# A change to a kernel

A Trainium2 kernel in raw Bass. Each change is traced through the code before it is run; then its result is given, and at the end why.

## The inputs

The reference program's inputs, by name, type and shape:

~~~text
x: float32 [3125, 128]
src: int32 [103125]
dst: int32 [103125]
edge_attr_64: float32 [103125, 64]
L0_gnn_W1: float32 [128, 128]
L0_gnn_b1: float32 [128]
L0_gnn_W2: float32 [128, 128]
L0_gnn_b2: float32 [128]
L1_gnn_W: float32 [128, 128]
L1_gnn_att: float32 [4, 32]
L2_gnn_gamma: float32 [128]
L2_gnn_beta: float32 [128]
L2_gnn_Wl: float32 [128, 256]
L2_gnn_bl: float32 [256]
L2_gnn_Wr: float32 [128, 256]
L2_gnn_br: float32 [256]
L2_gnn_att: float32 [2, 128]
L2_gnn_res_W: float32 [128, 128]
L2_gnn_bias: float32 [128]
L3_gnn_k2f_W: float32 [64, 128]
L3_gnn_Wi: float32 [128, 128]
L3_gnn_bi: float32 [128]
L3_gnn_Wj: float32 [128, 128]
L3_gnn_bj: float32 [128]
L3_gnn_res_int_W1: float32 [3, 128, 128]
L3_gnn_res_int_b1: float32 [3, 128]
L3_gnn_res_int_W2: float32 [3, 128, 128]
L3_gnn_res_int_b2: float32 [3, 128]
L3_gnn_dense_W: float32 [128, 128]
L3_gnn_dense_b: float32 [128]
L3_gnn_u: float32 [128]
L3_gnn_res_at_W1: float32 [2, 128, 128]
L3_gnn_res_at_b1: float32 [2, 128]
L3_gnn_res_at_W2: float32 [2, 128, 128]
L3_gnn_res_at_b2: float32 [2, 128]
~~~

## The kernel

This version passes the check below. Parts that the changes do not touch are left out, as marked.

~~~python
import math
from contextlib import ExitStack
import numpy as np
import concourse.bass as bass
from concourse import mybir
ALU = mybir.AluOpType
ACT = mybir.ActivationFunctionType
AX = mybir.AxisListType
F32 = mybir.dt.float32
I32 = mybir.dt.int32
BF16 = mybir.dt.bfloat16
FP16 = mybir.dt.float16
P = 128
F = 128
# ... lines 15 to 18 left out
SUB = 4
TILE = P * SUB
SENT = SUB - 1
RING = 4
DEEP = 6
# ... lines 24 to 41 left out
class Tile:
    def __init__(self, t, slot, rounds):
        self.t, self.slot, self.rounds = t, slot, rounds
        self.two = slot % 2
def over_tiles(eng, tiles, stages, head=1, ring=RING):
    full = tiles // ring
    def step(s_round, s_slot, static):
        for lag, stage in stages:
            slot = (s_slot - lag) % ring
            rounds = s_round if s_slot >= lag else s_round - 1
            t = rounds * ring + slot
            if not static or 0 <= t < tiles:
                stage(Tile(t, slot, rounds))
    for s in range(head * ring):
        step(s // ring, s % ring, True)
    with eng.Fori(head, full) as i:
        for s in range(ring):
            step(i, s, False)
    for s in range(full * ring, tiles + max(lag for lag, _ in stages)):
        step(s // ring, s % ring, True)
def wait_count(eng, sem, count):
    if not isinstance(count, int) or count > 0:
        eng.wait_ge(sem, count)
# ... lines 65 to 69 left out
        self.tiles = ins["src_flat"].shape[0]
# ... lines 71 to 73 left out
class Heads:
    def __init__(self, k, layer, heads, stride, tiles):
        self.heads, self.stride, self.cells = heads, stride, heads * stride
        self.lanes = self.cells if layer == 1 else 2 * self.cells
        self.zs = 1 if layer == 1 else heads
        self.att = [k.sb(f"att_cells{layer}_{h}", [F, self.cells]) for h in range(self.zs)]
# ... lines 80 to 82 left out
        self.partial = k.partial[:, 0:self.zs * tiles * WIN].rearrange("p (z t n) -> p z t n", z=self.zs, n=WIN)
# ... lines 84 to 118 left out
def load_everything(k):
    nc, ins = k.nc, k.ins
    B, T, N = k.blocks, k.tiles, k.n_nodes
    k.bank = [k.ctx.enter_context(nc.psum_tensor(f"bank{i}", [P, CHUNK], F32)) for i in range(BANKS)]
# ... lines 123 to 129 left out
    k.scores = k.partial[:, N:N + 4 * T * SUB]
# ... lines 131 to 135 left out
    k.src_low, k.src_high, k.cell = (k.scores[:, i * nq:(i + 1) * nq] for i in range(3))
    k.src_i = k.scores[:, 3 * nq:4 * nq].bitcast(I32)
# ... lines 138 to 155 left out
    k.rows = k.wide[:, :, :].rearrange("p a n -> p (a n)")[:, 0:T * WIN]
# ... lines 157 to 170 left out
    k.ident = k.sb("ident", [P, P])
# ... lines 172 to 206 left out
    k.attr = [rows[:, 0:2 * P] for rows in k.edge_rows]
# ... lines 208 to 215 left out
    k.sums = [nc.dram_tensor(f"sums{j}", [N + P, F], F32).ap() for j in range(SENT)]
# ... lines 217 to 221 left out
    matrices, rows, columns = (k.sb(name, [P, ins[name].shape[1]]) for name in ("matrices", "rows", "columns"))
    k.w = {}
    for packed, names in ((early_matrices, k.names["early_matrices"]), (early_rows, k.names["early_rows"]),
                          (matrices, k.names["matrices"]), (rows, k.names["rows"]), (columns, k.names["columns"])):
# ... lines 226 to 233 left out
    k.late_loads = [(early_matrices, ins["early_matrices"]),
                    (early_rows, ins["early_rows"].to_broadcast([P, ins["early_rows"].shape[1]])),
                    (matrices[:, :], ins["matrices"]),
                    (rows[:, :], ins["rows"].to_broadcast([P, ins["rows"].shape[1]]))]
# ... lines 238 to 242 left out
    with Stage(k, "setup") as st:
        loaded, made, flat = st.sem("loaded"), st.sem("made"), st.sem("flat")
        cast = st.sem("cast")
        with st.block() as block:
# ... lines 247 to 253 left out
            def _(pool):
# ... lines 255 to 257 left out
                pool.memset(k.ident[:, :], 0.0)
# ... lines 259 to 274 left out
                pool.affine_select(out=k.ident[:, :], in_=k.ident[:, :], compare_op=ALU.not_equal, fill=1.0,
# ... lines 276 to 381 left out
def turn_locals(k, pe, lo):
    pe.wait_ge(lo.local, 1)
    for b, at, n in local_blocks(k):
        pe.transpose(k.bank[b][0:n, 0:P], k.local[:, at:at + n], k.ident[:, :]).then_inc(lo.turned, 1)
# ... lines 386 to 436 left out
def project(k, name, src, jobs, clears=(), residual=None, late=(), fetch=()):
# ... lines 438 to 441 left out
    U, S = len(units), RING
    split = J - 1
    held = k.wide[:, :, :].rearrange("p a n -> p (a n)")
# ... lines 445 to 449 left out
    def rows(u, i):
        n = columns(u)
        kept = held[:, u * CHUNK:u * CHUNK + n] if jobs[i].table is not None else flat(u % S)[:, 0:n]
        return kept.rearrange("p (b f) -> p b f", f=width)
# ... lines 454 to 461 left out
    with Stage(k, name) as st:
# ... lines 463 to 468 left out
        with st.block() as block:
# ... lines 470 to 485 left out
            def _(dve):
                for n in range(U + 2):
                    if n < U:
                        for i, job in enumerate(jobs):
# ... lines 490 to 493 left out
                            if job.bias is None:
                                dve.tensor_copy(rows(n, i), got).then_inc(taken, 1)
                            else:
                                dve.tensor_tensor(rows(n, i), got, job.bias.unsqueeze(1).to_broadcast(
# ... lines 498 to 512 left out
            def _(act):
                for n in range(U + 2):
                    if n < U:
                        act.wait_ge(taken, n * J + split + 1)
                        wait_count(act, stored[n % S], 16 * (n // S))
                        act.copy(piece(n)[:, :, 0, :], rows(n, split)).then_inc(rounded[0], 1)
# ... lines 519 to 530 left out
            def _(pool):
                for ap, value in clears:
                    pool.memset(ap, value).then_inc(pool_cleared, 1)
                for n in range(U):
                    pool.wait_ge(rounded[0], n + 1)
                    wait_count(pool, rounded[2], n + 1 - S)
                    pool.tensor_tensor(rest(n), rows(n, split), piece(n)[:, :, 0, :], ALU.subtract).then_inc(cut1, 1)
# ... lines 538 to 545 left out
            def _(sp):
                def store_rows(u):
                    lo, hi = units[u]
                    for i, job in enumerate(jobs):
                        if job.table is not None:
                            sp.wait_ge(taken, u * J + i + 1)
                            sp.dma_start(job.table[lo * P:hi * P, :].rearrange("(b p) f -> p b f", p=P),
                                         rows(u, i)).then_inc(kept, 16)
# ... lines 554 to 569 left out
def split_rows(k, name, rows, rest, parts, late=(), clears=()):
    width = rows.shape[1] // k.blocks
# ... lines 572 to 575 left out
    with Stage(k, name) as st:
        rounded, left = ([st.sem(f"rounded{c}") for c in range(PARTS)],
                         [st.sem(f"left{c}") for c in range(PARTS - 1)])
        with st.block() as block:
            @block.scalar
            def _(act):
                for g in range(G):
                    act.copy(cut(parts[0], g), cut(rows, g)).then_inc(rounded[0], 1)
# ... lines 584 to 588 left out
            def _(dve):
                for c in range(PARTS - 1):
                    for g in range(G):
# ... lines 592 to 594 left out
                        dve.tensor_tensor(cut(rest, g), cut(rows if c == 0 else rest, g), cut(parts[c], g),
# ... lines 596 to 603 left out
def normalise(k, name, src, dst, relu=False, weigh=None, turned=None, func=None, scale=1.0, bias=0.0, total=None):
# ... lines 605 to 610 left out
    apart, both, spread_in, var, root, offset = (room[:, (6 + i) * B:(7 + i) * B] for i in range(6))
# ... lines 612 to 618 left out
    with Stage(k, name) as st:
# ... lines 620 to 624 left out
        with st.block() as block:
# ... lines 626 to 706 left out
            def _(pe):
                if turned is not None:
                    for g in range(G):
# ... lines 710 to 714 left out
                        for b in range(at.start, at.stop):
                            mm = pe.transpose(k.bank[g][:, (b - at.start) * P:(b - at.start + 1) * P], dst[:, b, :],
                                              k.ident[:, :])
# ... lines 718 to 721 left out
def gather(k, pool, table, g, gathers_begun, rows_loaded, t):
    pool.sem_inc(gathers_begun, 1)
    for j in range(SUB):
        mine = k.sources[:, t.t * SUB + j:t.t * SUB + j + 1]
        pool.indirect_dma_start(out=g[:, j, :], out_offset=None, in_=table,
                                in_offset=bass.IndirectOffsetOnAxis(ap=mine, axis=0)
                                ).then_inc(rows_loaded[t.slot][j], 16)
def gather_sems(st, ring=RING):
    rows_loaded = [[st.pool_dma_sem(f"rows_loaded{i}_{j}") for j in range(SUB)] for i in range(ring)]
    return st.sem("gathers_begun"), rows_loaded
def window_base(k, eng, t):
    return eng.value_load(k.base_i[0:1, bass.ds(t.t, 1)], min_val=0, max_val=k.n_nodes - WIN)
def repeated(k, one_pass, rows=False):
    reset_windows(k)
    with k.nc.Fori(0, k.passes):
        if not rows:
# ... lines 738 to 740 left out
def count_degrees(k):
# ... lines 742 to 744 left out
    held = k.acc[:, :, :].rearrange("p a n -> p (a n)").bitcast(FP16)
    more = k.h[:, :, :].rearrange("p b f -> p (b f)").bitcast(FP16)
    room = held.shape[1] // (T * SUB)
    same = [(held if w < room else more)[:, w % room * T * SUB:(w % room + 1) * T * SUB] for w in range(W)]
# ... lines 749 to 890 left out
def over_groups(eng, tiles, lags, body):
# ... lines 892 to 898 left out
    head = ceil_div(deepest + 2, 2)
    for g in range(2 * head):
        body(*[static(g - lag) for lag in lags])
    with eng.Fori(head, full // 2) as pair:
# ... lines 903 to 948 left out
def cell_one_hots(k, dve, slot, t, first_low=0, cell=None):
# ... lines 950 to 979 left out
def add_windows(k, pool, kept, adds_begun, added, g):
    pool.wait_ge(kept, g.g + 1)
    pool.sem_inc(adds_begun, 1)
# ... lines 983 to 1098 left out
def sum_counted(k, parts):
    def one_pass():
        T, again = k.tiles, k.counts[1][:, 0, :]
        with Stage(k, "counted") as st:
# ... lines 1103 to 1111 left out
            def tile(n):
                return k.nc.s_assert_within(n + T - k.rebuild, 0, T - 1,
                                            skip_runtime_bounds_check_because="fewer rounds than what is rebuilt")
            with st.block() as block:
                @block.sync
                def _(sp):
                    sp.sem_inc(free, 1)
                    for landed in begun[0:2]:
                        sp.sem_inc(landed, 16)
# ... lines 1121 to 1124 left out
                    with sp.Fori(0, k.rebuild) as n:
# ... lines 1126 to 1132 left out
                        sp.sem_inc(free, 1)
                        sp.wait_ge(begun[1], n * 16 + 32)
                        sp.sem_inc(rounds_done, 1)
                    sp.sem_inc(second_there, 1)
                    load_third(2)
                    def load(now):
                        if now is None:
                            return
                        if first(now):
                            sp.sem_inc(loaded[0], 16)
# ... lines 1143 to 1160 left out
                def _(pe):
# ... lines 1162 to 1165 left out
                    def sums(now):
# ... lines 1167 to 1178 left out
                    over_groups(pe, k.tiles, (0,), sums)
# ... lines 1180 to 1196 left out
    repeated(k, one_pass, rows=True)
def half_rounds(t):
    return t.rounds * 2 + (1 if t.slot >= 2 else 0)
def load_pair(k, sp, table, ends, pairs, windows, dst_loaded, win_loaded, pair):
# ... lines 1201 to 1204 left out
    for i, at in enumerate(ends):
        slot = 2 * pair.slot + i
        sp.dma_start(windows[slot][0:WROWS, 0:width],
                     table[bass.ds(at, WIN), :, :].rearrange("n c f -> (n c) f")).then_inc(win_loaded[slot], 16)
def load_window(k, sp, table, at, dst_loaded, win_loaded, t):
# ... lines 1210 to 1212 left out
    sp.dma_start(k.window[t.slot][0:WROWS, 0:width],
                 table[bass.ds(at, WIN), :, :].rearrange("n c f -> (n c) f")).then_inc(win_loaded[t.slot], 16)
# ... lines 1215 to 1217 left out
def scatter_filtered(k, table):
# ... lines 1219 to 1224 left out
    def one_pass():
        load_sources(k)
        with Stage(k, "filt") as st:
            loads_begun = st.sem("loads_begun")
            dst_loaded = [st.sem(f"dst_loaded{i}") for i in range(RING)]
            win_loaded = [st.sem(f"win_loaded{i}") for i in range(RING)]
# ... lines 1231 to 1249 left out
            with st.block() as block:
                @block.sync
                def _(sp):
                    def loads(t):
                        at = window_base(k, sp, t)
                        wait_count(sp, rows_ready, t.t + 1 - RING)
                        sp.sem_inc(loads_begun, 1)
                        load_window(k, sp, table, at, dst_loaded, win_loaded, t)
# ... lines 1258 to 1262 left out
                        sp.sem_inc(loads_begun, 1)
# ... lines 1264 to 1266 left out
                    over_tiles(sp, k.tiles, [(0, loads)])
                @block.tensor
                def _(pe):
                    def rows(t):
                        pe.wait_ge(onehot_t_ready, t.t + 1)
                        pe.wait_ge(win_loaded[t.slot], (t.rounds + 1) * 16)
                        wait_count(pe, msg_ready, t.t)
                        pe.sem_inc(products_begun, 1)
                        for j in range(SUB):
                            mm = pe.matmul(rows_bank[:, j * F:(j + 1) * F],
                                           k.onehot_t[t.two][:, j * P:(j + 1) * P],
                                           k.window[t.slot][:, 0:F], start=True, stop=True)
                        mm.then_inc(rows_ready, 1)
                    def filters(t):
                        pe.wait_ge(attr_loaded[t.two], (half_rounds(t) + 1) * 16)
                        pe.wait_ge(copied, t.t + 1)
                        pe.sem_inc(products_begun, 1)
# ... lines 1284 to 1287 left out
                    def dense(t, c):
                        first = isinstance(t.t, int) and t.t == 0 and c == 0
                        for b in range(full):
                            pe.matmul(k.bank[b][:, :], k.split[t.two][:, c, :],
                                      k.source_hot[t.two][:, b * CHUNK:(b + 1) * CHUNK], start=first,
                                      stop=c == PARTS - 1, skip_group_check=True)
                    def dense_front(t):
                        pe.wait_ge(hot_ready, t.t + 1)
                        pe.wait_ge(mid_ready, t.t + 1)
                        pe.sem_inc(products_begun, 1)
                        dense(t, 0)
                        dense(t, 1)
                    def dense_back(t):
                        pe.wait_ge(low_ready, t.t + 1)
                        pe.sem_inc(products_begun, 1)
                        dense(t, 2)
                        wait_count(pe, out_ready, t.t)
                        pe.sem_inc(products_begun, 1)
# ... lines 1306 to 1311 left out
                        pe.sem_inc(products_begun, 1)
# ... lines 1313 to 1316 left out
                    over_tiles(pe, k.tiles, [(1, filters), (2, dense_front), (0, rows), (2, dense_back)])
                @block.scalar
                def _(act):
# ... lines 1320 to 1336 left out
                    over_tiles(act, k.tiles, [(1, split), (0, copy_rows), (2, copy_out)])
                @block.vector
                def _(dve):
                    def onehots(t):
                        wait_count(dve, rows_ready, t.t - 1)
                        dve.wait_ge(dst_loaded[t.slot], (t.rounds + 1) * 16)
# ... lines 1343 to 1391 left out
                    over_tiles(dve, k.tiles, [(1, messages), (0, onehots), (1, source_hots), (1, places),
# ... lines 1393 to 1401 left out
                def _(pool):
                    def scatter(t):
                        pool.wait_ge(out_ready, t.t + 1)
                        pool.wait_ge(row_ready, t.t + 1)
                        for j in range(SENT):
                            wait_count(pool, scattered[1 - t.two][j], (half_rounds(t) + t.two) * 16)
                            pool.sem_inc(begun, 1)
                            pool.indirect_dma_start(
                                out=k.sums[j], out_offset=bass.IndirectOffsetOnAxis(
# ... lines 1411 to 1413 left out
                    over_tiles(pool, k.tiles, [(2, scatter)])
# ... lines 1415 to 1417 left out
    repeated(k, one_pass, rows=True)
# ... lines 1419 to 1427 left out
class RunningMerge:
# ... lines 1429 to 1438 left out
    def of(self, t, behind):
        g = t.rounds - behind
# ... lines 1441 to 1443 left out
    def turn_least(self, pe, part, bank):
        pe.wait_ge(self.step, self.at(part, 1))
        return pe.transpose(bank[0:1, 320:320 + self.cells], self.k.small[0:self.cells, 3:4],
                            self.k.ident[0:self.cells, 0:self.cells])
# ... lines 1448 to 1473 left out
    def take_best(self, dve, bank):
# ... lines 1475 to 1479 left out
        dve.tensor_tensor(k.small[0:heads, 12:12 + heads], change[0:heads, :], k.ident[0:heads, 0:heads],
# ... lines 1481 to 1488 left out
    def spread_columns(self, dve, part):
        k, cells, n = self.k, self.cells, part.size
        dve.wait_ge(self.raised, part.g + 1)
        sums, factors = part.columns(k.weight_sum[0:cells, :]), part.columns(k.factor)
        place = self.a.place[:, :].unsqueeze(1).to_broadcast([cells, n, WIN])
        dve.tensor_tensor(sums, sums, factors, ALU.mult).then_inc(self.step, 1)
# ... lines 1495 to 1497 left out
        dve.tensor_tensor(k.sum_cells[:, 0:n * WIN].rearrange("p (t n) -> p t n", n=WIN),
                          sums.unsqueeze(2).to_broadcast([cells, n, WIN]), place, ALU.mult).then_inc(self.step, 1)
    def scale_piece(self, dve, part, i, bank):
        lo, hi = part.piece(i)
        tiles = bass.ds(part.first + lo, hi - lo)
# ... lines 1503 to 1520 left out
    def rescale(self, act, part, i):
# ... lines 1522 to 1526 left out
        sums = k.acc[lanes, i // 2, lo:lo + half]
        act.mul(sums, sums, factor).then_inc(self.rescaled, 1)
# ... lines 1529 to 1624 left out
        self.raise_change(act, last)
        self.rescale(act, last, 2)
        self.rescale(act, last, 3)
def attend(k, name, a, table, table_dst):
    gat = a.zs > 1
    width = F * a.zs
    cells, heads, stride = a.cells, a.heads, a.stride
    ring, held = (DEEP + 2, DEEP + 2) if gat else (2 * DEEP, DEEP)
    pairs = [pair[:, :] for pair in k.dst_pair] + ([k.more_pair] if gat else [])
    windows = [window[:, :] for window in k.window] + (k.more_windows if gat else [])
    places = [hot[:, :] for hot in k.onehot_t] + [k.more_places if gat else k.zact[0][:, 1, :].bitcast(BF16)[:, 0:TILE]]
    def rows(t):
        if gat:
            return (k.g + k.more_g)[t.slot]
        both = k.g[t.slot // 2][:, :, :].rearrange("p j f -> p (j f)")
        return both[:, t.slot % 2 * TILE:(t.slot % 2 + 1) * TILE].rearrange("p (j f) -> p j f", f=F)
    def window(t):
        return windows[t.slot % held]
    def place_row(t):
        pair = pairs[t.slot % held // 2]
        return pair[:, t.two * TILE:(t.two + 1) * TILE]
    def place_hot(t):
        return places[t.slot % len(places)]
    def held_rounds(t):
        return t.rounds * (ring // held) + t.slot // held
    def lanes(t):
        first = t.two * cells if gat else 0
        return slice(first, first + cells)
    def z_bank(t, h):
        return k.bank[h * 2 + t.two]
    def score_bank(t):
        return k.bank[4 if gat else 2 + t.two][lanes(t), :]
    def weight_bank(t):
        return k.bank[5 if gat else 4 + t.two][:, 0:SUB * cells]
    def merge_bank(t):
        return k.bank[4 + t.two][:, :]
    def sum_bank(t):
        return k.bank[6][0:cells, 0:F] if gat else k.bank[6 + t.two][:, 0:cells]
    def turned_bank(t):
        return k.bank[7][:, 0:cells]
    def own_cells(h):
        return slice(h * stride, (h + 1) * stride)
    def top_bank(t):
        return k.bank[6][cells:cells + heads, 0:WIN]
    def weights(t):
        return k.edge_rows[t.two][:, 0:SUB * cells].rearrange("p (j c) -> p j c", c=cells)
    def raised(t):
        return k.raised[t.two][lanes(t), :]
    with Stage(k, name) as st:
        gathers_begun, rows_loaded = gather_sems(st, ring)
        loads_begun, scores_begun, turns_begun = st.sem("loads_begun"), st.sem("scores_begun"), st.sem("turns_begun")
        dst_loaded = [st.sem(f"dst_loaded{i}") for i in range(held // 2)]
        win_loaded = [st.sem(f"win_loaded{i}") for i in range(held)]
        onehot_t_ready, z_ready, slope_ready, act_ready = (st.sem("onehot_t_ready"), st.sem("z_ready"),
                                                           st.sem("slope_ready"), st.sem("act_ready"))
        score_ready, top_found, top_ready = st.sem("score_ready"), st.sem("top_found"), st.sem("top_ready")
        raised_ready, turned, weight_ready = st.sem("raised_ready"), st.sem("turned"), st.sem("weight_ready")
        sums_ready, kept = st.sem("sums_ready"), st.sem("kept")
        copied, sums_turned = st.sem("copied"), st.sem("sums_turned")
        cells_ready, top_turned, top_kept, best = (st.sem("cells_ready"), st.sem("top_turned"),
                                                   st.sem("top_kept"), st.sem("best"))
        lo = Locals(st)
        merge = None if gat else RunningMerge(k, st)
        with st.block() as block:
            @block.sync
            def _(sp):
                store_locals(k, sp, lo)
                sp.wait_ge(lo.limited, 1)
                def loads(pair):
                    ends = window_bases(k, sp, pair.t * 2, 2)
                    wait_count(sp, z_ready, pair.t * 2 + 2 - held)
                    sp.sem_inc(loads_begun, 1)
                    load_pair(k, sp, table_dst, ends, pairs, windows, dst_loaded, win_loaded, pair)
                over_tiles(sp, k.tiles // 2, [(0, loads)], head=2, ring=held // 2)
            @block.gpsimd
            def _(pool):
                for n in range(k.tiles):
                    t = Tile(n, n % ring, n // ring)
                    wait_count(pool, sums_ready, n + 1 - ring)
                    gather(k, pool, table, rows(t), gathers_begun, rows_loaded, t)
# ... lines 1705 to 1726 stand in the diff
                    pe.matmul(score_bank(t), a.far[:, :], place_hot(t)[0:HROWS, :], start=True, stop=gat,
                              skip_group_check=gat)
                    pe.wait_ge(act_ready, t.t + 1)
                    if gat:
                        for h in range(heads):
                            mm = pe.matmul(score_bank(t)[own_cells(h), :], a.att[h][:, own_cells(h)],
                                           k.zact[t.two][:, h, :], start=False, stop=True, skip_group_check=True)
                    else:
                        mm = pe.matmul(score_bank(t), a.att[0][:, :], k.zact[t.two][:, 0, :], start=False, stop=True)
                    mm.then_inc(score_ready, 1)
                def turn(t):
                    pe.wait_ge(raised_ready, t.t + 1)
                    wait_count(pe, weight_ready, t.t if gat else t.t - 1)
                    pe.sem_inc(turns_begun, 1)
                    if merge:
                        merge.beside_turn(pe, t, merge_bank(t))
                    for j in range(SUB):
                        mm = pe.transpose(weight_bank(t)[:, j * cells:(j + 1) * cells],
                                          raised(t)[:, j * P:(j + 1) * P], k.ident[lanes(t), lanes(t)])
                    mm.then_inc(turned, 1)
                def turn_top(t):
                    pe.wait_ge(cells_ready, t.t + 1)
                    wait_count(pe, best, t.t)
                    wait_count(pe, top_kept, t.t)
                    pe.sem_inc(turns_begun, 1)
                    pe.matmul(top_bank(t), a.own[lanes(t), :], k.top_cells[lanes(t), :], start=True,
                              stop=True).then_inc(top_turned, 1)
                def sums(t):
                    pe.wait_ge(weight_ready, t.t + 1)
                    wait_count(pe, copied if gat else kept, t.t if gat else t.t - 1)
                    if merge:
                        merge.finish_spreads(pe, t)
                    g = rows(t)
                    if gat:
                        for j in range(SUB):
                            for h in range(heads):
                                mm = pe.matmul(sum_bank(t)[own_cells(h), :], weights(t)[:, j, own_cells(h)],
                                               g[:, j, h * F:(h + 1) * F], start=(j == 0), stop=(j == SUB - 1))
                    else:
                        for j in range(SUB):
                            mm = pe.matmul(sum_bank(t), g[:, j, :], weights(t)[:, j, :], start=(j == 0),
                                           stop=(j == SUB - 1))
                    mm.then_inc(sums_ready, 1)
                def turn_sums(t):
                    pe.wait_ge(copied, t.t + 1)
                    wait_count(pe, kept, t.t)
                    pe.sem_inc(turns_begun, 1)
                    pe.transpose(turned_bank(t), k.tile_rows[t.two][:, :],
                                 k.ident[0:cells, 0:cells]).then_inc(sums_turned, 1)
                if gat:
# ... lines 1777 to 1783 stand in the diff
                copy_locals(k, act, lo)
                def activate(t):
                    act.wait_ge(z_ready, t.t + 1)
                    wait_count(act, score_ready, t.t - 1)
                    if gat:
                        for h in range(a.zs):
                            act.mul(k.zact[t.two][:, h, :], z_bank(t, h)[:, :], 0.2).then_inc(slope_ready, 1)
                    else:
                        act.activation(k.zact[t.two][:, 0, :], z_bank(t, 0)[:, :], ACT.Tanh).then_inc(act_ready, 1)
                def raise_scores(t):
                    act.wait_ge(top_ready, t.t + 1)
                    wait_count(act, turned, t.t - 1)
                    act.activation(raised(t), score_bank(t), ACT.Exp, bias=k.neg_top[lanes(t), bass.ds(t.t, 1)],
                                   accum_out=k.weight_sum[lanes(t), bass.ds(t.t, 1)]).then_inc(raised_ready, 1)
                def copy_sums(t):
                    act.wait_ge(sums_ready, t.t + 1)
                    wait_count(act, sums_turned, t.t - 1)
                    act.copy(k.tile_rows[t.two][:, :], sum_bank(t)).then_inc(copied, 1)
                def keep_sums(t):
                    act.wait_ge(sums_ready, t.t + 1)
                    c = F // heads
                    for h in range(heads):
                        m = act.copy(a.partial[h * c:(h + 1) * c, 0, bass.ds(t.t, 1), :].rearrange(
                            "p t n -> p (t n)"),
                            sum_bank(t)[h * c:(h + 1) * c, h * stride:h * stride + WIN])
                    m.then_inc(kept, 1)
                def merge_steps(t):
                    merge.beside_keeping(act, t)
                if gat:
                    over_tiles(act, k.tiles, [(3, raise_scores), (1, activate), (5, copy_sums)], ring=ring)
                else:
                    over_tiles(act, k.tiles, [(3, raise_scores), (1, activate), (5, keep_sums),
                                              (5, merge_steps)], head=3, ring=ring)
                    merge.tail_raise(act)
            @block.vector
            def _(dve):
                place(k, dve, lo)
                dve.wait_ge(lo.limited, 1)
                if merge:
                    dve.wait_ge(lo.turned, len(local_blocks(k)))
                    dve.memset(k.partial[:, k.tiles * WIN:2 * k.tiles * WIN], 0.0)
                def onehots(t):
                    wait_count(dve, score_ready, t.t + 1 - len(places))
                    dve.wait_ge(dst_loaded[t.slot % held // 2], (held_rounds(t) + 1) * 16)
                    make_onehot_t(k, dve, place_row(t), place_hot(t)).then_inc(onehot_t_ready, 1)
                def leaky(t):
                    for h in range(a.zs):
                        dve.wait_ge(slope_ready, t.t * a.zs + h + 1)
                        za = k.zact[t.two][:, h, :]
                        m = dve.tensor_tensor(za, za, z_bank(t, h)[:, :], ALU.max)
                    m.then_inc(act_ready, 1)
                def tops(t):
                    dve.wait_ge(score_ready, t.t + 1)
                    raw = k.neg_raw[lanes(t), t.two:t.two + 1]
                    dve.tensor_reduce(raw, score_bank(t), AX.X, ALU.max, negate=True).then_inc(top_found, 1)
                    dve.wait_ge(top_found, t.t + 1)
                    dve.tensor_scalar(k.neg_top[lanes(t), bass.ds(t.t, 1)], raw, NEAR, None,
                                      ALU.min).then_inc(top_ready, 1)
                    if gat:
                        wait_count(dve, top_turned, t.t - 1)
                        dve.wait_ge(top_ready, t.t + 1)
                        dve.tensor_scalar(k.top_cells[lanes(t), :], a.place[lanes(t), :],
                                          k.neg_top[lanes(t), bass.ds(t.t, 1)], -1.0, ALU.mult,
                                          ALU.mult).then_inc(cells_ready, 1)
                def edge_weights(t):
                    dve.wait_ge(turned, t.t + 1)
                    if merge:
                        if t.slot == 9 and (not isinstance(t.rounds, int) or t.rounds > 0):
                            dve.wait_ge(kept, t.rounds * ring)
                        merge.read_turn(dve, t, merge_bank(t))
                    wait_count(dve, sums_ready, t.t - 1)
                    dve.tensor_copy(k.edge_rows[t.two][:, 0:SUB * cells], weight_bank(t)).then_inc(weight_ready, 1)
                    if merge:
                        merge.behind_turn(dve, t)
                def best_of_nodes(t):
                    at = window_base(k, dve, t)
                    dve.wait_ge(top_turned, t.t + 1)
                    dve.tensor_copy(k.rows[0:heads, bass.ds(t.t * WIN, WIN)], top_bank(t)).then_inc(top_kept, 1)
                    wait_count(dve, best, t.t)
                    m = k.node_top[:, bass.ds(at, WIN)]
# ... lines 1864 to 1869 left out
                if gat:
                    over_tiles(dve, k.tiles, [(3, tops), (0, onehots), (6, keep_sums), (1, leaky),
                                              (4, best_of_nodes), (4, edge_weights)], ring=ring)
                else:
                    over_tiles(dve, k.tiles, [(0, onehots), (3, tops), (4, edge_weights)], head=3, ring=ring)
# ... lines 1875 to 1882 left out
def merge_gat(k):
    a, heads, cells = k.soft2, HEADS2, k.soft2.cells
    flat = k.rows[0:heads, :]
    half = GROUP // 2
    with Stage(k, "gatm") as st:
# ... lines 1888 to 1899 left out
        def lower_and_add(eng, now, past, first, last, lowered, add):
# ... lines 1901 to 1915 left out
            if now is not None and lo == hi:
                eng.sem_inc(lowered, 1)
        with st.block() as block:
            @block.vector
            def _(dve):
                def spread_and_add(now, past):
# ... lines 1922 to 1934 left out
                    if past is not None:
                        dve.wait_ge(scaled, past.g + 1)
                        dve.sem_inc(adds_begun, 1)
# ... lines 1938 to 1970 left out
            def _(pool):
                def rows(now, past):
                    if past is not None:
                        pool.wait_ge(rows_ready, past.g + 1)
                    def add(i, at):
                        wait_count(pool, rows_added, past.t + i)
                        z = k.node_sum[:, bass.ds(at, WIN)]
                        pool.tensor_tensor(z, z, kept_rows(past)[:, i * WIN:(i + 1) * WIN],
                                           ALU.add).then_inc(rows_added, 1)
                    lower_and_add(pool, now, past, half, GROUP, lowered[1], add)
                over_groups(pool, k.tiles, (0, 2), rows)
                pool.wait_ge(rows_added, k.tiles)
def divide_additive(k):
# ... lines 1984 to 1986 left out
    with Stage(k, "div1") as st:
        sums_turned, step, ready, taken = st.sem("sums_turned"), st.sem("step"), st.sem("ready"), st.sem("taken")
        finished = st.sem("finished")
        with st.block() as block:
            @block.tensor
            def _(pe):
                for b in range(B):
                    mm = pe.transpose(k.bank[7][:, b * heads:(b + 1) * heads], k.acc[0:heads, 1, b * P:(b + 1) * P],
                                      k.ident[0:heads, 0:heads])
                mm.then_inc(sums_turned, 1)
                for i, (lo, hi) in enumerate(cs):
                    for b in range(lo // P, hi // P):
                        mm = pe.transpose(k.bank[i][:, b * P - lo:(b + 1) * P - lo], k.acc[:, 0, b * P:(b + 1) * P],
                                          k.ident[:, :])
# ... lines 2001 to 2028 left out
def divide_gat(k):
# ... lines 2030 to 2033 left out
    with Stage(k, "div2") as st:
        sums_turned, step, ready = st.sem("sums_turned"), st.sem("step"), st.sem("ready")
        divided, summed, headed, finished = st.sem("divided"), st.sem("summed"), st.sem("headed"), st.sem("finished")
        with st.block() as block:
            @block.tensor
            def _(pe):
                for b in range(B):
                    mm = pe.transpose(k.bank[7][:, b * heads:(b + 1) * heads], k.node_sum[:, b * P:(b + 1) * P],
                                      k.ident[k.sum_lanes, k.sum_lanes])
                mm.then_inc(sums_turned, 1)
                for i, (lo, hi) in enumerate(cs):
                    wait_count(pe, divided, i - 1)
                    wait_count(pe, headed, i - 1)
                    for n, src in enumerate(srcs):
                        for b in range(lo // P, hi // P):
                            mm = pe.transpose(k.bank[n * 2 + i % 2][:, b * P - lo:(b + 1) * P - lo],
                                              src[:, b * P:(b + 1) * P], k.ident[:, :])
# ... lines 2051 to 2093 left out
def gcn_layer(k):
# ... lines 2095 to 2102 left out
    clears = [(table[0:N, :].rearrange("(b p) f -> p b f", p=P), zeros.unsqueeze(1).to_broadcast([P, B, F]), k.zeroed)
              for table in k.sums] + [(table[N:N + P, :], zeros, k.zeroed) for table in k.sums]
# ... lines 2105 to 2110 left out
def first_convolution(k, parts):
    units = [(lo // P, hi // P) for lo, hi in chunks(k.n_nodes)]
    U = len(units)
    rows, room, sums = k.wide[:, 0, :], k.wide[:, 1, :], k.acc[:, 0, :]
# ... lines 2115 to 2120 left out
    with Stage(k, "conv1") as st:
# ... lines 2122 to 2125 left out
        with st.block() as block:
            @block.tensor
            def _(pe):
                def products(u):
                    wait_count(pe, shifted, u + 1 - 4)
                    for i, b in enumerate(range(*units[u])):
                        mm = pe.matmul(product_bank(u)[:, i * P:(i + 1) * P], sums[:, b * P:(b + 1) * P],
                                       k.w["L0_gnn_W1"][:, :], start=True, stop=True)
                    mm.then_inc(product_ready, 1)
                def turns(u):
                    pe.wait_ge(scaled, u + 1)
                    wait_count(pe, kept, u + 1 - 4)
                    for i, b in enumerate(range(*units[u])):
                        mm = pe.transpose(turned_bank(u)[:, i * P:(i + 1) * P], rows[:, b * P:(b + 1) * P],
                                          k.ident[:, :])
# ... lines 2141 to 2147 left out
            def _(dve):
# ... lines 2149 to 2156 left out
                def scale(u):
                    dve.wait_ge(shifted, u + 1)
                    lo, hi = units[u]
                    dve.scalar_tensor_tensor(
                        out=columns(rows, u).rearrange("p (b f) -> p b f", f=F),
# ... lines 2162 to 2168 left out
            def _(act):
                def keep(u):
                    act.wait_ge(turned, u + 1)
                    act.copy(columns(sums, u), turned_bank(u)[:, 0:(units[u][1] - units[u][0]) * P]).then_inc(kept, 1)
                for n in range(U + 3):
                    if n < U:
                        act.wait_ge(scaled, n + 1)
                        act.copy(columns(parts[0], n), columns(rows, n)).then_inc(rounded[0], 1)
# ... lines 2177 to 2184 left out
            def _(pool):
                for n in range(U + 1):
                    if n < U:
                        pool.wait_ge(rounded[0], n + 1)
                        pool.tensor_tensor(columns(room, n), columns(rows, n), columns(parts[0], n),
# ... lines 2190 to 2199 left out
def second_convolution(k):
# ... lines 2201 to 2204 left out
    logits, sums = k.wide[:, 0, :].rearrange("p (b f) -> p b f", f=F), k.acc[:, 0, :]
    top, total, inverse = k.stat, k.stat2, k.inverse[:, 0:k.blocks]
    with Stage(k, "conv2") as st:
# ... lines 2208 to 2210 left out
        with st.block() as block:
            @block.tensor
            def _(pe):
                for u, (lo, hi) in enumerate(units):
                    for b in range(lo, hi):
                        mm = pe.matmul(k.bank[u][:, (b - lo) * P:(b - lo + 1) * P], sums[:, b * P:(b + 1) * P],
# ... lines 2217 to 2269 left out
def additive_layer(k):
# ... lines 2271 to 2275 left out
    repeated(k, one_pass, rows=True)
    divide_additive(k)
def gat_layer(k):
# ... lines 2279 to 2290 left out
    repeated(k, one_pass, rows=True)
# ... lines 2292 to 2431 left out
def load_sources(k):
    B, nq = k.blocks, k.tiles * SUB
    k.src_f = k.scores[:, nq:2 * nq]
    k.src_c = k.scores[:, 2 * nq:3 * nq]
    k.earlier = k.fb[:, 0:SENT * P].rearrange("p (j e) -> p j e", e=P)
    N = k.n_nodes
# ... lines 2438 to 2465 left out
def collect_sums(k):
    B, units = k.blocks, [(lo // P, hi // P) for lo, hi in chunks(k.n_nodes)]
    held = [k.wide[:, 0, :], k.wide[:, 1, :], k.acc[:, 1, :]]
# ... lines 2469 to 2471 left out
    with Stage(k, "coll") as st:
        loaded = [[st.sem(f"loaded{u}_{n}") for n in range(SENT)] for u in range(len(units))]
        turned, added = st.sem("turned"), st.sem("added")
        with st.block() as block:
            @block.sync
            def _(sp):
                for u, (lo, hi) in enumerate(units):
                    for n, table in enumerate(k.sums):
                        sp.dma_start(strip(held[n], lo, hi), table[0:k.n_nodes, :].rearrange(
                            "(p b) f -> p b f", b=B)[:, lo:hi, :]).then_inc(loaded[u][n], 16)
            @block.tensor
            def _(pe):
                for u, (lo, hi) in enumerate(units):
                    for n in range(SENT):
                        pe.wait_ge(loaded[u][n], 16)
                        for b in range(lo, hi):
                            mm = pe.matmul(k.bank[u][:, (b - lo) * P:(b - lo + 1) * P], strip(held[n], lo, hi)[:, b - lo, :],
                                           k.ident[:, :], start=n == 0 and b == lo, stop=n == SENT - 1,
                                           skip_group_check=True)
# ... lines 2491 to 2517 left out
def store_nodes(k):
    n, units = k.out.shape[0], [(lo // P, hi // P) for lo, hi in chunks(k.n_nodes)]
    full = n // P
    with Stage(k, "out") as st:
        turned, added, stored = st.sem("turned"), st.sem("added"), st.sem("stored")
        with st.block() as block:
            @block.tensor
            def _(pe):
                for u, (lo, hi) in enumerate(units):
                    for b in range(lo, hi):
                        mm = pe.transpose(k.bank[u][:, (b - lo) * P:(b - lo + 1) * P], k.fa[:, b * P:(b + 1) * P],
                                          k.ident[:, :])
# ... lines 2530 to 2562 left out
def kernel(**inputs):
# ... lines 2564 to 2571 left out
    blocks, tiles = ceil_div(n, P), ceil_div(n_edges, 2 * TILE) * 2
# ... lines 2573 to 2593 left out
    packs = {
# ... lines 2595 to 2599 left out
        "rows": [(name, arrays[name].reshape(1, -1)) for name in ("L2_gnn_bl", "L2_gnn_br", "L3_gnn_bj")],
# ... lines 2601 to 2611 left out
    ins = {name: nc.dram_tensor(f"in_{name}", a.shape, _mybir.dt.from_np(a.dtype), kind="ExternalInput").ap()
# ... lines 2613 to 2617 left out
~~~

## The check

Each version is built for the chip and then run in the instruction-level simulator with its race detector on. The run must end, and the outputs must be finite and agree with the reference within bounds. A version can fail by a data race, a semaphore race, a deadlock, NaN or inf, wrong values, a read of memory that it has not written, or a refusal by the build. The simulator fills memory that was never written with NaN and refuses most reads of bytes that still belong to an earlier tile.

## Change 1, to the kernel above

~~~diff
--- before.py
+++ after.py
@@ -1705,22 +1705,36 @@
             @block.tensor
             def _(pe):
                 turn_locals(k, pe, lo)
-                def features(t):
+                def turn_rows(t, j):
+                    g = rows(t)
+                    pe.wait_ge(rows_loaded[t.slot][j], (t.rounds + 1) * 16)
+                    for h in range(a.zs):
+                        pe.matmul(z_bank(t, h)[:, j * P:(j + 1) * P], g[:, j, h * F:(h + 1) * F],
+                                  k.ident[:, :], is_transpose=True, start=(j == 0), stop=False,
+                                  skip_group_check=True)
+                def features_begin(t):
+                    wait_count(pe, act_ready, t.t - 1)
+                    pe.sem_inc(turns_begun, 1)
+                    turn_rows(t, 0)
+                def features_second(t):
+                    turn_rows(t, 1)
+                def features_third(t):
+                    turn_rows(t, 2)
+                def features_end(t):
                     pe.wait_ge(win_loaded[t.slot % held], (held_rounds(t) + 1) * 16)
                     pe.wait_ge(onehot_t_ready, t.t + 1)
-                    wait_count(pe, act_ready, t.t - 1)
-                    g = rows(t)
-                    for j in range(SUB):
-                        pe.wait_ge(rows_loaded[t.slot][j], (t.rounds + 1) * 16)
-                        for h in range(a.zs):
-                            pe.matmul(z_bank(t, h)[:, j * P:(j + 1) * P], g[:, j, h * F:(h + 1) * F],
-                                      k.ident[:, :], is_transpose=True, start=(j == 0), stop=False,
-                                      skip_group_check=True)
+                    pe.sem_inc(turns_begun, 1)
+                    turn_rows(t, 3)
                     for h in range(a.zs):
                         mm = pe.matmul(z_bank(t, h)[:, :], window(t)[0:WROWS, h * F:(h + 1) * F],
                                        place_hot(t)[0:WROWS, :], start=False, stop=True,
                                        skip_group_check=True)
                     mm.then_inc(z_ready, 1)
+                def features(t):
+                    features_begin(t)
+                    features_second(t)
+                    features_third(t)
+                    features_end(t)
                 def scores(t):
                     wait_count(pe, raised_ready, t.t - 1)
                     pe.sem_inc(scores_begun, 1)
@@ -1777,7 +1791,8 @@
                     over_tiles(pe, k.tiles, [(3, scores), (1, features), (6, turn_sums), (4, turn_top), (4, turn),
                                              (5, sums)], ring=ring)
                 else:
-                    over_tiles(pe, k.tiles, [(3, scores), (1, features), (4, turn), (5, sums)], head=3, ring=ring)
+                    over_tiles(pe, k.tiles, [(1, features_begin), (3, scores), (1, features_second), (4, turn),
+                                             (1, features_third), (5, sums), (1, features_end)], head=3, ring=ring)
                     merge.tail_turns(pe)
             @block.scalar
             def _(act):
~~~

### Trace

1. The diff, hunk by hunk.
 - `turn_rows(t, j)`: new helper. It waits on `rows_loaded[t.slot][j]`, then transposes `g[:, j, ...]` into columns `j*P:(j+1)*P` of `z_bank(t, h)`.
 - `features_begin`: the `act_ready` wait, a new increment of `turns_begun`, and piece 0.
 - `features_second`, `features_third`: pieces 1 and 2.
 - `features_end`: the `win_loaded` and `onehot_t_ready` waits, a `turns_begun` increment, piece 3, the window matmul and `z_ready`.
 - `features`: the four in sequence, kept for the gat branch.
 - The non-gat `over_tiles` list on the tensor engine: the four pieces interleaved with `scores`, `turn` and `sums`.

2. Banks in the non-gat branch. `z_bank` is `k.bank[h * 2 + t.two]` with h = 0, so banks 0 and 1. Scores use banks 2 and 3, weights and merge 4 and 5, sums 6 and 7. Does leaving a z group open across other groups spoil its written-bits? The Trainium skill's PSUM page states that a starting matmul clears bits over the 2 KiB bank and quadrants it writes, and only that bank. Between `features_begin(t)` and `features_end(t)` the printed groups write banks 2 to 7 only. Piece 0 carries `start=(j == 0)`, later pieces do not, and the window matmul adds with `start=False`. The order within the bank stays 0, 1, 2, 3, window. This closes.

3. Steady-state reuse of banks 0 and 1. At step s = 10, `features_begin(9)` writes bank 1, last used by tile 7. It waits `act_ready >= 8`, which needs tile 7's Tanh to have finished reading `z_bank(7, 0)`. Tile 8 waits for 7, covering tile 6 in bank 0. At the last tile T-1 the wait is T-2, covering T-3. From tile 2 on, reuse is ordered by `wait_count(pe, act_ready, t.t - 1)`. For tiles 0 and 1 the count is -1 and 0, and `wait_count` then emits nothing; step 7 takes these up.

4. Does moving `features_begin(s-1)` ahead of `scores(s-3)` make a cycle? `features_begin(s-1)` needs `act_ready >= s-2`; `scores(s-3)` has `pe.wait_ge(act_ready, t.t + 1)`, also s-2. The value is identical. Activating tile s-3 needs `z_ready` s-2 (step s-2) and `score_ready >= s-4` (`scores(s-5)`, step s-2). Both precede step s. The gather of tile s-1 needs `sums_ready >= s-12`, reached at step s-8 with ring 12. No printed cycle.

5. Does delaying `features_end(s-1)` behind `turn(s-4)` and `sums(s-5)` make one? Take s = 10.
 - `turn(6)` needs `raised_ready >= 7`. The scalar engine issues that raise in its step 9, before `activate(8)`; just before it in that queue is step 8's work, whose `activate(7)` needs `z_ready` 8, given at tensor step 8.
 - `turn(6)` also needs `weight_ready >= 5`, the vector engine's step 8.
 - `sums(5)` needs `weight_ready >= 6` (vector step 9, after `onehots(9)`) and `kept >= 4` (scalar step 8). `onehots(9)` needs `score_ready >= 10 - len(places)`; with four places this is 6, given by `scores(5)` at step 8.
 - `loads` for the pair holding tile 9 needs `z_ready >= 8 + 2 - 6 = 4`.
 None needs `z_ready` 10. What `merge.beside_turn` and `finish_spreads` wait for is left out, so that part stays open.

6. `turns_begun`. Printed lines only increment it, from the tensor engine, and no printed line waits on it. More increments per tile can satisfy no printed wait early. `is_transpose` operands, dtypes and shapes equal the removed ones, and `turn_rows(t, 3)` covers the fourth of SUB = 4 pieces. `rows_loaded` waits stay one per piece at `(t.rounds + 1) * 16`. This closes too.

7. The removed order: in the old `features`, `win_loaded` and `onehot_t_ready` were waited on before the first transpose. In the new one they come before piece 3. Did those waits protect anything besides the window matmul's operands? For tile 0 the engine's stream is now: `turn_locals`, `features_begin(0)` with its `act_ready` wait absent, `sem_inc(turns_begun)`, the wait `rows_loaded[0][0] >= 16`, then a write of bank 0 columns 0 to 127.
 `turn_locals` itself has written PSUM: `pe.transpose(k.bank[b][0:n, 0:P], k.local[:, at:at + n], ...).then_inc(lo.turned, 1)`. Same columns, and bank 0 if the blocks are numbered from 0. The turned locals must be read out of these banks by another engine. The scalar engine begins with `copy_locals(k, act, lo)`; the vector engine in this branch also waits `lo.turned`. The body of `copy_locals` and the numbering in `local_blocks` are left out.

8. What orders that read before the new write? `rows_loaded[0][0]` comes from the gpsimd queue: `wait_count(pool, sums_ready, n + 1 - ring)` is 1 - 12 = -11, so no wait, then `gather` at once. No `lo` semaphore is waited on in that path; its gather reads `k.sources` and `table`. The gather may land before, during or after the copy out of bank 0. The tensor engine's own order gives only that the transpose of locals precedes the new transpose, not that its reader is done.

9. What ordered it before? `onehot_t_ready >= 1` needs the vector engine past `dve.wait_ge(lo.limited, 1)` and past `dst_loaded`. Those loads come from the sync queue, which first runs `store_locals(k, sp, lo)` and waits `lo.limited`; `win_loaded` hangs on the same queue. A store of the locals cannot come directly from PSUM, since the skill's PSUM page states that DMA cannot touch it, so it needs the scalar copy. That chain put the bank read before tile 0's first write. In `features_end` the chain still stands, but pieces 0, 1 and 2 of tile 0 now precede it. Tile 1 in bank 1 is safe: `features_begin(1)` comes after `features_end(0)`.

10. The gat branch. `features(t)` calls `features_begin` first, so tile 0 there writes banks 0 and 2 after `turn_locals` with the same missing order. Both layers are exposed, whichever runs first.

11. Weighing. Accumulation groups, steady-state bank reuse and printed wait cycles close. The hidden merge waits leave a small chance of a hang. The fault met first is at the start of an attention stage: tensor writes to bank 0 and the scalar engine's read of the turned locals from bank 0 have no semaphore between them, and the PSUM page names a same bank and quadrant access by two engines as a collision. It holds unless left-out lines of `turn_locals` wait for the copy or `local_blocks` avoids bank 0. The forecast is a data race on that bank.

Verdict before the run: it fails with a data race (chance of passing: 21 in 100).

### Result

The version failed with a data race.

~~~text
PsumBankConflict: PSUM bank conflict (core 0): PE WRITE(bank0) and the earlier Activation READ(bank0) both use PSUM bank 0, partitions 0-31, and nothing orders them: the earlier instruction is Activation instruction #758 and engine PE is only synchronized with Activation instructions through #757.
Prior Instruction I-16420 : ACT TensorCopy wait:S[add_local_turned]>=1 out=[dt.bfloat16@wide_set:[[12800, 128], [1, 128]]] in=[dt.float32@bank0_set:[[512, 128], [1, 128]]]  update:S[add_local_copied]++1
Current Instruction I-14418 :  PE Matmult wait:S[add_rows_loaded0_0]>=16 out=[dt.float32@bank0_set:[[512, 128], [1, 128]]] in=[dt.float32@ident_set:[[128, 128], [1, 128]], dt.float32@gathered0_set:[[1024, 128], [1, 128]]] start_tensor_calc=True stop_tensor_calc=False is_transpose=True tile_size=(128, 128) tile_position=(0, 0) 
~~~

## Trying a fix

Steps 7 to 9 found this fault. The PE Matmult I-14418, which waits for add_rows_loaded0_0, is `features_begin(0)` writing bank0. The Activation instruction #758 is the read of the turned locals, and PE is synchronized only through #757. The two removed first-tile waits must precede piece 0.

~~~diff
--- before.py
+++ after.py
@@ -1706,4 +1706,6 @@
             def _(pe):
                 turn_locals(k, pe, lo)
+                pe.wait_ge(win_loaded[0], 16)
+                pe.wait_ge(onehot_t_ready, 1)
                 def turn_rows(t, j):
                     g = rows(t)
~~~

Before any attention write, the tensor engine now passes the same two waits that guarded tile 0 in the passing kernel, in both branches. Neither first load nor first one-hot waits for tensor work beyond `turn_locals`, so the waits add no cycle, and later increments stay ordered as before. The interleaving is kept. The remaining risk is a left-out merge wait that needs the delayed `z_ready`, or a merge access that the first fault hid. Chance of passing: 84 in 100.

The patched version passed the check.

The run confirms the order of the bank read before tile 0's first write; the patched version was not run on a chip. The patch cures the fault by putting both guards before the stage's first z write. It gives up tile 0's early transposes, not the interleaving. The cause's "two removed first-tile waits must" is too strong: the change moved them into `features_end`, and for this pair a wait on the scalar copy's own increment, `add_local_copied`, before piece 0 would give the order too.

## Why change 1 failed

The deciding rule is in the message and in the Trainium skill's PSUM page: two engines on one bank and quadrant must be ordered.

Before the change, the waits for `win_loaded` and `onehot_t_ready` stood before the first transpose and ordered it after the scalar engine's read of the turned locals. How `store_locals` follows that copy is left out, so the chain itself is inferred; that the two waits together give the order is shown by the patched run.

By that page, overlap on a chip raises `PSUM_COLLISION` and the reader mostly gets wrong data; an earlier write would also replace the locals.

The trace in hindsight. Steps 7 to 9 decided it, and they hold.

The message settles the doubts of step 7: bank 0 is used, and the scalar copy of the turned locals reads it. Steps 7 and 9 rested on the left-out `copy_locals`, `local_blocks` and `store_locals`.

The possible hang through hidden merge waits in steps 5 and 11 did not appear in the patched version, which keeps the interleaved calls and the late `z_ready`. Step 10's exposure of the gat branch follows from the printed calls but was not shown by a run, since the check stopped at the `add` semaphores; the two waits of the patched version stand ahead of that branch too.

To carry over. When waits move behind a PSUM write, check what else they ordered before it. On the first trips, where reuse counts are zero or negative, look for an earlier read or write by another engine in the same bank and quadrant that no remaining wait orders.
